# A change to a kernel

A Trainium2 kernel in Tile for eight cores. Each change is traced through the code before it is run; then its result is given, and at the end why.

## The inputs

From the reference program:

~~~python
kernel_name = 'mk_xattn_ffn_d1_seqx_r8_41d876'
~~~

The reference program's inputs, by name, type and shape, before any split over the cores:

~~~text
x: bfloat16 [4, 256, 256]
ctx_1024: bfloat16 [4, 256, 128]
L0_xattn_in_proj_w: bfloat16 [256, 128]
L0_xattn_conv_w: bfloat16 [256, 4]
L0_xattn_conv_b: bfloat16 [256]
L0_xattn_x_proj_w: bfloat16 [40, 256]
L0_xattn_dt_proj_w: bfloat16 [256, 8]
L0_xattn_dt_proj_b: bfloat16 [256]
L0_xattn_A_log: bfloat16 [256, 16]
L0_xattn_D: bfloat16 [256]
L0_ffn_wg: bfloat16 [8, 256]
L0_ffn_gate_w: bfloat16 [8, 256, 512]
L0_ffn_up_w: bfloat16 [8, 256, 512]
L0_ffn_down_w: bfloat16 [8, 512, 256]
L0_ffn_shared_gate_w: bfloat16 [256, 512]
L0_ffn_shared_up_w: bfloat16 [256, 512]
L0_ffn_shared_down_w: bfloat16 [512, 256]
~~~

## The kernel

This version passes the check below.

~~~python
import numpy as np
import ml_dtypes
import concourse.bass as bass
import concourse.tile as tile
from concourse import mybir
BF = mybir.dt.bfloat16
F32 = mybir.dt.float32
AF = mybir.ActivationFunctionType
ALU = mybir.AluOpType
GROUPS = [list(range(8))]
def input_shard_spec():
    return {
        "ctx_1024": (("core_b", "hbm"), None, None),
        "L0_xattn_dt_proj_w": ("core_a", None),
        "L0_xattn_dt_proj_b": ("core_a",),
        "L0_xattn_A_log": ("core_a", None),
        "L0_xattn_D": ("core_a",),
    }
def _consts():
    p = np.arange(128)
    m = np.arange(128)
    sel = (p[:, None, None] % 32 == 8 * np.arange(4)[None, :, None] + m[None, None, :] // 16)
    win = np.arange(248)[None, :] == 120 + m[:, None] // 16
    parts = [sel.reshape(128, 512), win]
    return np.concatenate([a.astype(np.float32) for a in parts], axis=1).astype(ml_dtypes.bfloat16)
def kernel(tc, ins, outs):
    nc = tc.nc
    x, ctx = ins["x"], ins["ctx_1024"]
    out = outs[0]
    c_sel = nc.inline_tensor(_consts(), name="kconst_b")
    with tc.sbuf_pool(name="c", bufs=1) as cp, tc.sbuf_pool(name="w", bufs=1) as wp, tc.sbuf_pool(
        name="s", bufs=1
    ) as sp, tc.psum_pool(name="pa", bufs=3) as pa, tc.psum_pool(name="pb", bufs=2) as pb, tc.psum_pool(
        name="pm", bufs=1
    ) as pm, tc.manual_schedule():
        body(tc, nc, ins, x, ctx, out, c_sel, cp, wp, sp, pa, pb, pm)
def body(tc, nc, ins, x, ctx, out, c_sel, cp, wp, sp, pa, pb, pm):
    V, S, G, T, Q = nc.vector, nc.scalar, nc.gpsimd, nc.tensor, nc.sync
    NU = 4
    cw = sp.tile([128, 2, 4], BF, name="cw")
    ipw = sp.tile([128, 2, 128], BF, name="ipw")
    ctxn = sp.tile([128, 2, 128], BF, name="ctxn")
    cvb = sp.tile([128, 2], BF, name="cvb")
    zr = sp.tile([128, 256], BF, name="zr")
    xk = [sp.tile([64, 256], BF, name=f"xk{c}") for c in range(2)]
    dtl = sp.tile([8, 256], BF, name="dtl")
    xbc = sp.tile([128, 2, 256], BF, name="xbc")
    dtw = sp.tile([128, 8], BF, name="dtw")
    alog = sp.tile([128, 16], BF, name="alog")
    dtb = sp.tile([128, 1], BF, name="dtb")
    dD = sp.tile([128, 1], BF, name="dD")
    wgn = sp.tile([8, 256], BF, name="wgn")
    csel = cp.tile([128, 760], BF, name="csel")
    ident = cp.tile([128, 128], BF, name="ident")
    id32 = cp.tile([128, 128], F32, name="id32")
    xpw = ins["L0_xattn_x_proj_w"]
    warm = cp.tile([128, 256], BF, name="warm")
    V.memset(warm[:], 0.0)
    S.preload_act_table_set("silu_and_others")
    Q.dma_start(out=cw[:], in_=ins["L0_xattn_conv_w"].rearrange("(k p) d -> p k d", p=128))
    Q.dma_start(out=ipw[:], in_=ins["L0_xattn_in_proj_w"].rearrange("(k p) d -> p k d", p=128))
    Q.dma_start(out=ctxn[:], in_=ctx[0].rearrange("(k p) d -> p k d", p=128))
    Q.dma_start(out=dtl[:], in_=xpw[0:8, :])
    for i in range(2):
        Q.dma_start(
            out=xbc[:, i, :], in_=xpw[8 + 16 * i : 24 + 16 * i, :].unsqueeze(0).to_broadcast([8, 16, 256])
        )
    Q.dma_start(out=csel[:], in_=c_sel[:, :])
    Q.dma_start(out=wgn[:], in_=ins["L0_ffn_wg"][:, :])
    pid = Q.partition_id()
    Q.dma_start(out=zr[:], in_=x.rearrange("b l c -> (b l) c")[bass.ds((pid % 4) * 256 + (pid // 4) * 128, 128), :])
    for c in range(2):
        Q.dma_start(out=xk[c][:], in_=x[:, bass.ds(pid * 16 + 128 * c, 16), :])
    G.memset(ident[:], 0.0)
    G.affine_select(
        out=ident[:], in_=ident[:], compare_op=ALU.not_equal, fill=1.0, base=0, pattern=[[-1, 128]],
        channel_multiplier=1,
    )
    G.dma_start(out=cvb[:], in_=ins["L0_xattn_conv_b"].rearrange("(k p) -> p k", p=128))
    G.dma_start(out=dtw[:], in_=ins["L0_xattn_dt_proj_w"][:, :])
    G.dma_start(out=dtb[:], in_=ins["L0_xattn_dt_proj_b"][:].unsqueeze(1))
    G.dma_start(out=alog[:], in_=ins["L0_xattn_A_log"][:, :])
    G.dma_start(out=dD[:], in_=ins["L0_xattn_D"][:].unsqueeze(1))
    sel = csel[:, 0:512]
    win = csel[:, 512:760]
    gw = wp.tile([128, 9, 2, 512], BF, name="gw")
    uw = wp.tile([128, 9, 2, 512], BF, name="uw")
    dw = wp.tile([128, 9, 4, 256], BF, name="dw")
    def load(t, n, pat, e0, e1):
        if e0 == 8:
            Q.dma_start(out=t[:, 8], in_=ins[f"L0_ffn_shared_{n}_w"].rearrange(pat[2:], p=128))
        else:
            Q.dma_start(out=t[:, e0:e1], in_=ins[f"L0_ffn_{n}_w"][e0:e1].rearrange(pat, p=128))
    GP, DP = "e (k p) i -> p e k i", "e (k p) i -> p e k i"
    GP1, DP1 = "  (k p) i -> p k i", "  (k p) i -> p k i"
    load(gw, "gate", GP1, 8, 9)
    load(uw, "up", GP1, 8, 9)
    for e in range(0, 8, 2):
        load(gw, "gate", GP, e, e + 2)
    for e in range(0, 6, 2):
        load(uw, "up", GP, e, e + 2)
    pwm = pm.tile([128, 256], F32, name="pwm", tag="po")
    def keep_warm(n):
        for _ in range(n):
            T.matmul(pwm[:], lhsT=warm[:, 0:128], rhs=warm[:], start=True, stop=True)
    keep_warm(11)
    ctxT = sp.tile([128, 259], BF, name="ctxT")
    V.memset(ctxT[:, 0:3], 0.0)
    dA = [[sp.tile([128, 4, 130], F32, name=f"dA{c}{q}") for q in range(NU)] for c in range(2)]
    dBu = [[sp.tile([128, 4, 130], BF, name=f"dBu{c}{q}") for q in range(NU)] for c in range(2)]
    hs = [[sp.tile([128, 4, 130], F32, name=f"hs{c}{q}") for q in range(NU)] for c in range(2)]
    hc = [[sp.tile([128, 4, 128], BF, name=f"hc{c}{q}") for q in range(NU)] for c in range(2)]
    dub = [[sp.tile([128, 4, 128], BF, name=f"dub{c}{q}") for q in range(NU)] for c in range(2)]
    eps = cp.tile([128, 1], F32, name="eps")
    nhalf = cp.tile([128, 1], F32, name="nhalf")
    V.memset(eps[:], 1e-5)
    V.memset(nhalf[:], -0.5)
    for c in range(2):
        for q in range(NU):
            V.memset(dA[c][q][:, :, 0:2], 0.0)
            V.memset(dBu[c][q][:, :, 0:2], 0.0)
    vpid = V.partition_id()
    h = vpid // 4
    V.tensor_copy(id32[:], ident[:])
    cw32 = sp.tile([128, 4], F32, name="cw32")
    diag = sp.tile([128, 2, 4, 128], BF, name="diag")
    wk = sp.tile([128, 2, 4, 128], BF, name="wk")
    V.tensor_copy(cw32[:], cw[:, 1, :])
    for i, k in ((0, 0), (0, 1), (0, 2), (0, 3), (1, 0)):
        V.tensor_scalar(
            out=diag[:, i, k, :], in0=ident[:], scalar1=cw[:, i, k : k + 1], scalar2=None, op0=ALU.mult
        )
    for k in range(1, 4):
        S.activation(diag[:, 1, k, :], ident[:], AF.Copy, scale=cw32[:, k : k + 1])
    pw = [pa.tile([128, 512], F32, name="pw", tag="a") for _ in range(2)]
    T.matmul(pw[0][:], lhsT=ipw[:, 0, :], rhs=diag[:, 0].rearrange("p k e -> p (k e)"), start=True, stop=True)
    pt = pb.tile([128, 2, 128], BF, name="pt", tag="b")
    for i in range(2):
        T.transpose(pt[:, i, :], ctxn[:, i, :], ident[:])
    keep_warm(1)
    T.matmul(pw[1][:], lhsT=ipw[:, 1, :], rhs=diag[:, 1].rearrange("p k e -> p (k e)"), start=True, stop=True)
    ptd = pb.tile([8, 128], BF, name="ptd", tag="b")
    T.transpose(ptd[:], dtw[:], ident[:])
    wkf = wk[:].rearrange("p a k e -> p a (k e)")
    V.tensor_copy(wkf[:, 0, 0:256], pw[0][:, 0:256])
    S.copy(wkf[:, 0, 256:512], pw[0][:, 256:512])
    V.tensor_copy(ctxT[:, 3:259], pt[:].rearrange("p k d -> p (k d)"))
    S.copy(wkf[:, 1, 0:256], pw[1][:, 0:256])
    V.tensor_copy(wkf[:, 1, 256:512], pw[1][:, 256:512])
    dtwT = sp.tile([8, 128], BF, name="dtwT")
    V.tensor_copy(dtwT[:], ptd[:])
    pu = pa.tile([128, 2, 256], F32, name="pu", tag="a")
    for i in range(2):
        for k in range(4):
            T.matmul(pu[:, i, :], lhsT=wk[:, i, k, :], rhs=ctxT[:, k : k + 256], start=(k == 0), stop=(k == 3))
    u = sp.tile([128, 2, 256], BF, name="u")
    for i in range(2):
        S.activation(u[:, i, :], pu[:, i, :], AF.Silu, bias=cvb[:, i : i + 1])
    S.preload_act_table_set("natural_log_exp_and_others")
    zst = sp.tile([128, 6], F32, name="zst")
    zmv = sp.tile([128, 2], F32, name="zmv")
    V.bn_stats(zst[:], zr[:])
    V.bn_aggr(zmv[:], zst[:])
    zve = sp.tile([128, 1], F32, name="zve")
    zrs = sp.tile([128, 1], F32, name="zrs")
    G.tensor_tensor(zve[:], zmv[:, 1:2], eps[:], op=ALU.add)
    G.tensor_tensor(zrs[:], zve[:], nhalf[:], op=ALU.pow)
    pwd = pb.tile([128, 2, 128], F32, name="pwd", tag="b")
    for k in range(2):
        T.matmul(pwd[:, k, :], lhsT=dtl[:, k * 128 : (k + 1) * 128], rhs=dtwT[:], start=True, stop=True)
    ptb = pa.tile([128, 4, 128], BF, name="ptb", tag="a")
    for i in range(2):
        for k in range(2):
            T.transpose(ptb[:, 2 * i + k, :], xbc[:, i, k * 128 : (k + 1) * 128], ident[:])
    wdt = sp.tile([128, 2, 128], BF, name="wdt")
    V.tensor_copy(wdt[:], pwd[:])
    wbc = sp.tile([128, 2, 2, 128], BF, name="wbc")
    V.tensor_copy(wbc[:].rearrange("p a b c -> p (a b c)"), ptb[:].rearrange("p a b -> p (a b)"))
    A = sp.tile([128, 16], F32, name="A")
    S.activation(A[:], alog[:], AF.Exp)
    selA = sp.tile([128, 32, 16], BF, name="selA")
    um = sp.tile([128, 256], BF, name="um")
    pd = pb.tile([128, 256], F32, name="pd", tag="b")
    for k in range(2):
        T.matmul(pd[:], lhsT=wdt[:, k, :], rhs=u[:, k, :], start=(k == 0), stop=(k == 1))
    pbc = pa.tile([128, 2, 256], F32, name="pbc", tag="a")
    for i in range(2):
        for k in range(2):
            T.matmul(pbc[:, i, :], lhsT=wbc[:, i, k, :], rhs=u[:, k, :], start=(k == 0), stop=(k == 1))
    dm = sp.tile([128, 256], F32, name="dm")
    de = sp.tile([128, 256], F32, name="de")
    dl = sp.tile([128, 256], F32, name="dl")
    bc = sp.tile([128, 2, 256], BF, name="bc")
    delta = sp.tile([128, 256], BF, name="delta")
    du = sp.tile([128, 256], BF, name="du")
    CS = [slice(0, 128), slice(128, 256)]
    V.tensor_scalar(out=dm[:, CS[0]], in0=pd[:, CS[0]], scalar1=dtb[:], scalar2=40.0, op0=ALU.add, op1=ALU.min)
    V.tensor_copy(um[:], u[:].rearrange("p k l -> p (k l)")[:, bass.ds(h * 256, 256)])
    V.tensor_scalar(out=dm[:, CS[1]], in0=pd[:, CS[1]], scalar1=dtb[:], scalar2=40.0, op0=ALU.add, op1=ALU.min)
    S.activation(de[:, CS[0]], dm[:, CS[0]], AF.Exp)
    S.activation(dl[:, CS[0]], de[:, CS[0]], AF.Ln, bias=1.0)
    S.activation(de[:, CS[1]], dm[:, CS[1]], AF.Exp)
    S.activation(dl[:, CS[1]], de[:, CS[1]], AF.Ln, bias=1.0)
    V.tensor_tensor(
        selA[:], sel.rearrange("p (r n) -> p r n", n=16), A[:].unsqueeze(1).to_broadcast([128, 32, 16]), op=ALU.mult
    )
    V.tensor_copy(bc[:, 0, :], pbc[:, 0, :])
    S.copy(bc[:, 1, :], pbc[:, 1, :])
    for c in range(2):
        V.scalar_tensor_tensor(delta[:, CS[c]], pd[:, CS[c]], dtb[:], dl[:, CS[c]], op0=ALU.add, op1=ALU.max)
        V.tensor_tensor(du[:, CS[c]], delta[:, CS[c]], um[:, CS[c]], op=ALU.mult)
        if c == 0:
            zn = sp.tile([128, 256], F32, name="zn")
            V.tensor_scalar(out=zn[:], in0=zr[:], scalar1=zmv[:, 0:1], scalar2=zrs[:], op0=ALU.subtract, op1=ALU.mult)
    units = [(c, q) for c in range(2) for q in range(NU)]
    def feed(c, q):
        cs = CS[c]
        qs = slice(32 * q, 32 * q + 32)
        pA = pa.tile([128, 4, 128], F32, name="pA", tag="a")
        pB = pb.tile([128, 4, 128], F32, name="pB", tag="b")
        for r in range(4):
            T.matmul(
                pA[:, r, :], lhsT=selA[qs, 8 * r : 8 * r + 8, :].rearrange("p a n -> p (a n)"), rhs=delta[qs, cs],
                start=True, stop=True,
            )
        for r in range(4):
            T.matmul(pB[:, r, :], lhsT=sel[qs, 128 * r : 128 * r + 128], rhs=du[qs, cs], start=True, stop=True)
        S.activation(dA[c][q][:, :, 2:130], pA[:], AF.Exp, scale=-1.0)
        if (c, q) == (0, 0):
            dub[0][0] = pB
        else:
            S.copy(dub[c][q][:], pB[:])
    def drive(c, q):
        V.tensor_tensor(
            dBu[c][q][:, :, 2:130], dub[c][q][:],
            bc[:, 0, CS[c]].unsqueeze(1).to_broadcast([128, 4, 128]), op=ALU.mult,
        )
    def scan(c, q):
        V.tensor_tensor_scan(
            hs[c][q][:].rearrange("p a l -> p (a l)"), dA[c][q][:].rearrange("p a l -> p (a l)"),
            dBu[c][q][:].rearrange("p a l -> p (a l)"), 0.0, op0=ALU.mult, op1=ALU.add,
        )
    def readout(c, q):
        if c == 0:
            G.tensor_copy(dBu[1][q][:, :, 1:2], hs[0][q][:, :, 129:130])
        G.tensor_tensor(
            hc[c][q][:], hs[c][q][:, :, 2:130], bc[:, 1, CS[c]].unsqueeze(1).to_broadcast([128, 4, 128]), op=ALU.mult
        )
    pys = {}
    def fold(c, q):
        if q == 0:
            pys[c] = pm.tile([128, 128], F32, name="py", tag="py")
            T.matmul(pys[c][:], lhsT=diagD[:], rhs=um[:, CS[c]], start=True, stop=False)
        for r in range(4):
            g = 4 * q + r
            T.matmul(
                pys[c][:], lhsT=win[:, 120 - 8 * g : 248 - 8 * g], rhs=hc[c][q][:, r, :], start=False, stop=(g == 15)
            )
    X = [sp.tile([128, 8, 16], F32, name=f"X{c}") for c in range(2)]
    F = [sp.tile([128, 4, 256], BF, name=f"F{c}") for c in range(2)]
    sz = sp.tile([128, 256], F32, name="sz")
    diagD = sp.tile([128, 128], BF, name="diagD")
    yg = [sp.tile([128, 128], F32, name=f"yg{c}") for c in range(2)]
    def gate(c):
        V.tensor_tensor(yg[c][:], pys[c][:], sz[:, CS[c]], op=ALU.mult)
    def exchange(c):
        with tc.collective(replica_groups=GROUPS, shared_outs=[X[c][:]], sems=1) as cc:
            (rs,) = cc.sems
            n = cc.remote_dma_broadcast_einops(
                X[c][:], yg[c][:], remote_sem=rs, rearrange="R p (S a) -> S p R a"
            )
            cc.wait_inc(rs, n, acquire=[X[c][:]])
    feed(0, 0)
    drive(0, 0)
    feed(0, 1)
    scan(0, 0)
    G.tensor_scalar(out=diagD[:], in0=ident[:], scalar1=dD[:], scalar2=None, op0=ALU.mult)
    readout(0, 0)
    feed(0, 2)
    drive(0, 1)
    drive(0, 2)
    scan(0, 1)
    feed(0, 3)
    readout(0, 1)
    drive(0, 3)
    scan(0, 2)
    readout(0, 2)
    ze = sp.tile([128, 256], F32, name="ze")
    zl = sp.tile([128, 256], F32, name="zl")
    zs = sp.tile([128, 256], F32, name="zs")
    feed(1, 0)
    S.activation(ze[:], zn[:], AF.Exp, scale=-1.0)
    S.activation(zl[:], ze[:], AF.Ln, bias=1.0)
    S.activation(zs[:], zl[:], AF.Exp, scale=-1.0)
    G.tensor_tensor(sz[:], zn[:], zs[:], op=ALU.mult)
    fold(0, 0)
    scan(0, 3)
    readout(0, 3)
    feed(1, 1)
    fold(0, 1)
    fold(0, 2)
    drive(1, 0)
    scan(1, 0)
    drive(1, 1)
    feed(1, 2)
    pwg = pb.tile([128, 2, 8], BF, name="pwg", tag="b")
    for k in range(2):
        T.transpose(pwg[:, k, :], wgn[:, k * 128 : (k + 1) * 128], ident[0:8, 0:8])
    wgT = sp.tile([128, 2, 8], F32, name="wgT")
    fold(0, 3)
    gate(0)
    exchange(0)
    readout(1, 0)
    V.tensor_copy(wgT[:], pwg[:])
    feed(1, 3)
    st = {}
    def ln_stats(c):
        ptx = pm.tile([64, 256], F32, name="ptx", tag="misc")
        Xk = X[c][:].rearrange("p (k b) a -> p k (b a)", k=2)
        for k in range(2):
            cols = slice(128 * k, 128 * k + 128)
            T.matmul(ptx[:, cols], lhsT=ident[0:64, 0:64], rhs=xk[c][:, cols], start=True, stop=False)
            T.matmul(ptx[:, cols], lhsT=Xk[:, k, :], rhs=id32[:], start=False, stop=True)
        Xb = sp.tile([128, 2, 64], BF, name=f"Xb{c}")
        G.tensor_copy(Xb[:], Xk)
        if c == 0:
            G.memset(uw[0:1, 6, 0, 0:1], 0.0)
            load(uw, "up", GP, 6, 8)
            load(dw, "down", DP1, 8, 9)
            load(dw, "down", DP, 0, 2)
            load(dw, "down", DP, 2, 4)
        else:
            G.memset(dw[0:1, 4, 0, 0:1], 0.0)
            load(dw, "down", DP, 4, 6)
            load(dw, "down", DP, 6, 8)
        s6 = sp.tile([64, 6], F32, name=f"s6{c}")
        mv = sp.tile([64, 2], F32, name=f"mv{c}")
        V.bn_stats(s6[:], ptx[:])
        V.bn_aggr(mv[:], s6[:])
        rstd = sp.tile([64, 1], F32, name=f"rstd{c}")
        if c == 0:
            lv = sp.tile([64, 1], F32, name="lv")
            S.activation(lv[:], mv[:, 1:2], AF.Ln, bias=eps[0:64, :])
            S.activation(rstd[:], lv[:], AF.Exp, scale=-0.5)
            S.preload_act_table_set("silu_and_others")
        else:
            ve = sp.tile([64, 1], F32, name="ve")
            G.tensor_tensor(ve[:], mv[:, 1:2], eps[0:64, :], op=ALU.add)
            G.tensor_tensor(rstd[:], ve[:], nhalf[0:64, :], op=ALU.pow)
        st[c] = dict(ptx=ptx, Xb=Xb, mv=mv, rstd=rstd)
    def ln_apply(c):
        d = st[c]
        xt = sp.tile([64, 256], F32, name=f"xt{c}")
        V.tensor_scalar(
            out=xt[:], in0=d["ptx"][:], scalar1=d["mv"][:, 0:1], scalar2=d["rstd"][:], op0=ALU.subtract, op1=ALU.mult
        )
        pxh = pm.tile([128, 2, 64], F32, name="pxh", tag="misc")
        for k in range(2):
            T.transpose(pxh[:, k, :], xt[:, 128 * k : 128 * k + 128], id32[0:64, 0:64])
        d["xb"] = xb = sp.tile([128, 2, 64], BF, name=f"xb{c}")
        d["xh"] = xh = sp.tile([128, 2, 64], F32, name=f"xh{c}")
        V.tensor_copy(xb[:], pxh[:])
        S.copy(xh[:], pxh[:])
        d["xtb"] = xtb = sp.tile([64, 256], BF, name=f"xtb{c}")
        G.tensor_copy(xtb[:], xt[:])
    def logits(c):
        d = st[c]
        pl = pm.tile([64, 8], F32, name="pl", tag="misc")
        d["pl"] = pl
        for k in range(2):
            T.matmul(pl[:], lhsT=d["xh"][:, k, :], rhs=wgT[:, k, :], start=(k == 0), stop=(k == 1))
    def route(c):
        d = st[c]
        pl = d["pl"]
        lg = sp.tile([64, 8], F32, name=f"lg{c}")
        V.tensor_copy(lg[:], pl[:])
        m8 = sp.tile([64, 8], F32, name=f"m8{c}")
        V.max(m8[:], lg[:])
        nb = sp.tile([64, 1], F32, name=f"nb{c}")
        V.tensor_scalar(out=nb[:], in0=m8[:, 0:1], scalar1=m8[:, 1:2], scalar2=-0.5, op0=ALU.add, op1=ALU.mult)
        th = sp.tile([64, 8], F32, name=f"th{c}")
        S.activation(th[:], lg[:], AF.Tanh, bias=nb[:])
        mk = sp.tile([64, 8], F32, name=f"mk{c}")
        V.tensor_scalar(out=mk[:], in0=lg[:], scalar1=m8[:, 1:2], scalar2=0.5, op0=ALU.is_ge, op1=ALU.mult)
        we = sp.tile([64, 8], BF, name=f"we{c}")
        V.scalar_tensor_tensor(we[:], th[:], 1.0, mk[:], op0=ALU.add, op1=ALU.mult)
        wd = sp.tile([64, 8, 64], BF, name=f"wd{c}")
        d["wd"] = wd
        V.tensor_tensor(
            wd[:], ident[0:64, 0:64].unsqueeze(1).to_broadcast([64, 8, 64]),
            we[:].unsqueeze(2).to_broadcast([64, 8, 64]), op=ALU.mult,
        )
    def spread(c):
        d = st[c]
        d["xw"] = xw = sp.tile([128, 2, 8, 64], BF, name=f"xw{c}")
        for k in range(2):
            px = pb.tile([128, 8, 64], F32, name="px", tag="b")
            T.matmul(
                px[:].rearrange("p e t -> p (e t)"), lhsT=d["xtb"][:, 128 * k : 128 * k + 128],
                rhs=d["wd"][:].rearrange("p e t -> p (e t)"), start=True, stop=True,
            )
            if k == 0:
                S.copy(xw[:, k], px[:])
            else:
                V.tensor_copy(xw[:, k], px[:])
    SETS = ([8], [0, 1], [2, 3], [4, 5], [6, 7])
    def up(c, j, gate_side):
        d = st[c]
        es = SETS[j]
        ne = len(es)
        pool, tag, wt = (pa, "a", gw) if gate_side else (pb, "b", uw)
        p = pool.tile([128, 2, 4, 64], F32, name="ph", tag=tag)
        for i, e in enumerate(es):
            for f in range(4):
                for k in range(2):
                    xr = d["xb"][:, k, :] if gate_side or e == 8 else d["xw"][:, k, e, :]
                    T.matmul(
                        p[:, i, f, :], lhsT=wt[:, e, k, 128 * f : 128 * f + 128], rhs=xr, start=(k == 0), stop=(k == 1)
                    )
        if gate_side:
            d["sg", j] = sg = sp.tile([128, 2, 4, 64], BF, name=f"sg{c}{j}")
            S.activation(sg[:, 0:ne], p[:, 0:ne], AF.Silu)
        else:
            d["at", j] = at = sp.tile([128, 2, 4, 64], BF, name=f"at{c}{j}")
            V.tensor_tensor(at[:, 0:ne], d["sg", j][:, 0:ne], p[:, 0:ne], op=ALU.mult)
    def start_out(c):
        d = st[c]
        d["po"] = po = pm.tile([128, 128], F32, name="po", tag="po")
        for k in range(2):
            T.matmul(
                po[64 * k : 64 * k + 64, :], lhsT=d["Xb"][:, k, :], rhs=ident[:], start=True, stop=False,
                skip_group_check=True,
            )
            T.matmul(
                po[64 * k : 64 * k + 64, :], lhsT=ident[0:64, 0:64], rhs=xk[c][:, 128 * k : 128 * k + 128],
                start=False, stop=False, skip_group_check=True,
            )
    def down(c, j):
        d = st[c]
        po = d["po"]
        for i, e in enumerate(SETS[j]):
            for f in range(4):
                for k in range(2):
                    T.matmul(
                        po[64 * k : 64 * k + 64, :], lhsT=d["at", j][:, i, f, :],
                        rhs=dw[:, e, f, 128 * k : 128 * k + 128],
                        start=False, stop=(e == 7 and f == 3), skip_group_check=True,
                    )
    def finish(c):
        po = st[c]["po"]
        fo = sp.tile([128, 128], BF, name=f"fo{c}")
        V.tensor_copy(fo[:], po[:])
        with tc.collective(replica_groups=GROUPS, shared_outs=[F[c][:]], sems=1) as cc:
            (rs,) = cc.sems
            n = 0
            for k in range(2):
                n += cc.remote_dma_broadcast_einops(
                    F[c][:, :, 128 * k : 128 * k + 128], fo[64 * k : 64 * k + 64, :],
                    remote_sem=rs, repeat="R (b a) c -> S (R a) b c", sizes={"b": 4},
                )
            cc.wait_inc(rs, n, acquire=[F[c][:]])
        Q.dma_start(out=out[:, 128 * c : 128 * c + 128, :].rearrange("b p c -> p b c"), in_=F[c][:])
    scan(1, 1)
    fold(1, 0)
    keep_warm(6)
    drive(1, 2)
    readout(1, 1)
    scan(1, 2)
    drive(1, 3)
    ln_stats(0)
    readout(1, 2)
    fold(1, 1)
    keep_warm(6)
    scan(1, 3)
    readout(1, 3)
    ln_apply(0)
    up(0, 0, True)
    up(0, 0, False)
    logits(0)
    up(0, 1, True)
    route(0)
    fold(1, 2)
    up(0, 2, True)
    fold(1, 3)
    gate(1)
    exchange(1)
    spread(0)
    up(0, 3, True)
    up(0, 1, False)
    up(0, 4, True)
    up(0, 2, False)
    ln_stats(1)
    up(0, 3, False)
    up(0, 4, False)
    start_out(0)
    for j in range(2):
        down(0, j)
    ln_apply(1)
    for j in range(2, 4):
        down(0, j)
    logits(1)
    route(1)
    down(0, 4)
    finish(0)
    up(1, 0, True)
    up(1, 0, False)
    spread(1)
    up(1, 1, True)
    up(1, 2, True)
    up(1, 1, False)
    up(1, 3, True)
    up(1, 2, False)
    up(1, 4, True)
    up(1, 3, False)
    up(1, 4, False)
    start_out(1)
    for j in range(5):
        down(1, j)
    finish(1)
~~~

## The check

Each version is built for the chip and then run in the instruction-level simulator with its race detector on. The run must end, and the outputs must be finite and agree with the reference within bounds. A version can fail by a data race, a semaphore race, a deadlock, NaN or inf, wrong values, a read of memory that it has not written, or a refusal by the build. The simulator fills memory that was never written with NaN and refuses most reads of bytes that still belong to an earlier tile. Tile gives a tile its slot at its first write; tiles of one tag take their slots in the order in which the code first writes them, while other ready work may be reordered; a deadlock over slots is found when the kernel is built.

## Change 1, to the kernel above

~~~diff
--- before.py
+++ after.py
@@ -106,22 +106,19 @@
     keep_warm(11)
     ctxT = sp.tile([128, 259], BF, name="ctxT")
     V.memset(ctxT[:, 0:3], 0.0)
+    eps = cp.tile([128, 1], F32, name="eps")
+    nhalf = cp.tile([128, 1], F32, name="nhalf")
+    V.memset(eps[:], 1e-5)
+    V.memset(nhalf[:], -0.5)
     dA = [[sp.tile([128, 4, 130], F32, name=f"dA{c}{q}") for q in range(NU)] for c in range(2)]
     dBu = [[sp.tile([128, 4, 130], BF, name=f"dBu{c}{q}") for q in range(NU)] for c in range(2)]
     hs = [[sp.tile([128, 4, 130], F32, name=f"hs{c}{q}") for q in range(NU)] for c in range(2)]
     hc = [[sp.tile([128, 4, 128], BF, name=f"hc{c}{q}") for q in range(NU)] for c in range(2)]
     dub = [[sp.tile([128, 4, 128], BF, name=f"dub{c}{q}") for q in range(NU)] for c in range(2)]
-    eps = cp.tile([128, 1], F32, name="eps")
-    nhalf = cp.tile([128, 1], F32, name="nhalf")
-    V.memset(eps[:], 1e-5)
-    V.memset(nhalf[:], -0.5)
     for c in range(2):
         for q in range(NU):
             V.memset(dA[c][q][:, :, 0:2], 0.0)
             V.memset(dBu[c][q][:, :, 0:2], 0.0)
-    vpid = V.partition_id()
-    h = vpid // 4
-    V.tensor_copy(id32[:], ident[:])
     cw32 = sp.tile([128, 4], F32, name="cw32")
     diag = sp.tile([128, 2, 4, 128], BF, name="diag")
     wk = sp.tile([128, 2, 4, 128], BF, name="wk")
@@ -132,8 +129,11 @@
         )
     for k in range(1, 4):
         S.activation(diag[:, 1, k, :], ident[:], AF.Copy, scale=cw32[:, k : k + 1])
+    vpid = V.partition_id()
+    h = vpid // 4
     pw = [pa.tile([128, 512], F32, name="pw", tag="a") for _ in range(2)]
-    T.matmul(pw[0][:], lhsT=ipw[:, 0, :], rhs=diag[:, 0].rearrange("p k e -> p (k e)"), start=True, stop=True)
+    for k in range(4):
+        T.matmul(pw[0][:, 128 * k : 128 * k + 128], lhsT=ipw[:, 0, :], rhs=diag[:, 0, k], start=True, stop=True)
     pt = pb.tile([128, 2, 128], BF, name="pt", tag="b")
     for i in range(2):
         T.transpose(pt[:, i, :], ctxn[:, i, :], ident[:])
@@ -141,6 +141,10 @@
     T.matmul(pw[1][:], lhsT=ipw[:, 1, :], rhs=diag[:, 1].rearrange("p k e -> p (k e)"), start=True, stop=True)
     ptd = pb.tile([8, 128], BF, name="ptd", tag="b")
     T.transpose(ptd[:], dtw[:], ident[:])
+    ptb = pm.tile([128, 4, 128], BF, name="ptb", tag="py")
+    for i in range(2):
+        for k in range(2):
+            T.transpose(ptb[:, 2 * i + k, :], xbc[:, i, k * 128 : (k + 1) * 128], ident[:])
     wkf = wk[:].rearrange("p a k e -> p a (k e)")
     V.tensor_copy(wkf[:, 0, 0:256], pw[0][:, 0:256])
     S.copy(wkf[:, 0, 256:512], pw[0][:, 256:512])
@@ -149,33 +153,22 @@
     V.tensor_copy(wkf[:, 1, 256:512], pw[1][:, 256:512])
     dtwT = sp.tile([8, 128], BF, name="dtwT")
     V.tensor_copy(dtwT[:], ptd[:])
+    keep_warm(2)
     pu = pa.tile([128, 2, 256], F32, name="pu", tag="a")
     for i in range(2):
         for k in range(4):
             T.matmul(pu[:, i, :], lhsT=wk[:, i, k, :], rhs=ctxT[:, k : k + 256], start=(k == 0), stop=(k == 3))
+    pwd = pb.tile([128, 2, 128], F32, name="pwd", tag="b")
+    for k in range(2):
+        T.matmul(pwd[:, k, :], lhsT=dtl[:, k * 128 : (k + 1) * 128], rhs=dtwT[:], start=True, stop=True)
+    wdt = sp.tile([128, 2, 128], BF, name="wdt")
+    V.tensor_copy(wdt[:], pwd[:])
+    wbc = sp.tile([128, 2, 2, 128], BF, name="wbc")
+    V.tensor_copy(wbc[:].rearrange("p a b c -> p (a b c)"), ptb[:].rearrange("p a b -> p (a b)"))
     u = sp.tile([128, 2, 256], BF, name="u")
     for i in range(2):
         S.activation(u[:, i, :], pu[:, i, :], AF.Silu, bias=cvb[:, i : i + 1])
     S.preload_act_table_set("natural_log_exp_and_others")
-    zst = sp.tile([128, 6], F32, name="zst")
-    zmv = sp.tile([128, 2], F32, name="zmv")
-    V.bn_stats(zst[:], zr[:])
-    V.bn_aggr(zmv[:], zst[:])
-    zve = sp.tile([128, 1], F32, name="zve")
-    zrs = sp.tile([128, 1], F32, name="zrs")
-    G.tensor_tensor(zve[:], zmv[:, 1:2], eps[:], op=ALU.add)
-    G.tensor_tensor(zrs[:], zve[:], nhalf[:], op=ALU.pow)
-    pwd = pb.tile([128, 2, 128], F32, name="pwd", tag="b")
-    for k in range(2):
-        T.matmul(pwd[:, k, :], lhsT=dtl[:, k * 128 : (k + 1) * 128], rhs=dtwT[:], start=True, stop=True)
-    ptb = pa.tile([128, 4, 128], BF, name="ptb", tag="a")
-    for i in range(2):
-        for k in range(2):
-            T.transpose(ptb[:, 2 * i + k, :], xbc[:, i, k * 128 : (k + 1) * 128], ident[:])
-    wdt = sp.tile([128, 2, 128], BF, name="wdt")
-    V.tensor_copy(wdt[:], pwd[:])
-    wbc = sp.tile([128, 2, 2, 128], BF, name="wbc")
-    V.tensor_copy(wbc[:].rearrange("p a b c -> p (a b c)"), ptb[:].rearrange("p a b -> p (a b)"))
     A = sp.tile([128, 16], F32, name="A")
     S.activation(A[:], alog[:], AF.Exp)
     selA = sp.tile([128, 32, 16], BF, name="selA")
@@ -197,6 +190,13 @@
     V.tensor_scalar(out=dm[:, CS[0]], in0=pd[:, CS[0]], scalar1=dtb[:], scalar2=40.0, op0=ALU.add, op1=ALU.min)
     V.tensor_copy(um[:], u[:].rearrange("p k l -> p (k l)")[:, bass.ds(h * 256, 256)])
     V.tensor_scalar(out=dm[:, CS[1]], in0=pd[:, CS[1]], scalar1=dtb[:], scalar2=40.0, op0=ALU.add, op1=ALU.min)
+    zst = sp.tile([128, 6], F32, name="zst")
+    zmv = sp.tile([128, 2], F32, name="zmv")
+    zrs = sp.tile([128, 1], F32, name="zrs")
+    V.bn_stats(zst[:], zr[:])
+    V.bn_aggr(zmv[:], zst[:])
+    G.tensor_tensor(zrs[:], zmv[:, 1:2], eps[:], op=ALU.add)
+    G.tensor_tensor(zrs[:], zrs[:], nhalf[:], op=ALU.pow)
     S.activation(de[:, CS[0]], dm[:, CS[0]], AF.Exp)
     S.activation(dl[:, CS[0]], de[:, CS[0]], AF.Ln, bias=1.0)
     S.activation(de[:, CS[1]], dm[:, CS[1]], AF.Exp)
@@ -209,9 +209,6 @@
     for c in range(2):
         V.scalar_tensor_tensor(delta[:, CS[c]], pd[:, CS[c]], dtb[:], dl[:, CS[c]], op0=ALU.add, op1=ALU.max)
         V.tensor_tensor(du[:, CS[c]], delta[:, CS[c]], um[:, CS[c]], op=ALU.mult)
-        if c == 0:
-            zn = sp.tile([128, 256], F32, name="zn")
-            V.tensor_scalar(out=zn[:], in0=zr[:], scalar1=zmv[:, 0:1], scalar2=zrs[:], op0=ALU.subtract, op1=ALU.mult)
     units = [(c, q) for c in range(2) for q in range(NU)]
     def feed(c, q):
         cs = CS[c]
@@ -235,17 +232,22 @@
             dBu[c][q][:, :, 2:130], dub[c][q][:],
             bc[:, 0, CS[c]].unsqueeze(1).to_broadcast([128, 4, 128]), op=ALU.mult,
         )
-    def scan(c, q):
+    def scan(c, q, r0=0, r1=4):
         V.tensor_tensor_scan(
-            hs[c][q][:].rearrange("p a l -> p (a l)"), dA[c][q][:].rearrange("p a l -> p (a l)"),
-            dBu[c][q][:].rearrange("p a l -> p (a l)"), 0.0, op0=ALU.mult, op1=ALU.add,
-        )
-    def readout(c, q):
+            hs[c][q][:, r0:r1].rearrange("p a l -> p (a l)"), dA[c][q][:, r0:r1].rearrange("p a l -> p (a l)"),
+            dBu[c][q][:, r0:r1].rearrange("p a l -> p (a l)"), 0.0, op0=ALU.mult, op1=ALU.add,
+        )
+    def read(eng, c, q, r0, r1):
+        eng.tensor_tensor(
+            hc[c][q][:, r0:r1], hs[c][q][:, r0:r1, 2:130],
+            bc[:, 1, CS[c]].unsqueeze(1).to_broadcast([128, r1 - r0, 128]), op=ALU.mult,
+        )
+    def readout(c, q, nv=0):
+        if nv:
+            read(V, c, q, 4 - nv, 4)
+        read(G, c, q, 0, 4 - nv)
         if c == 0:
             G.tensor_copy(dBu[1][q][:, :, 1:2], hs[0][q][:, :, 129:130])
-        G.tensor_tensor(
-            hc[c][q][:], hs[c][q][:, :, 2:130], bc[:, 1, CS[c]].unsqueeze(1).to_broadcast([128, 4, 128]), op=ALU.mult
-        )
     pys = {}
     def fold(c, q):
         if q == 0:
@@ -274,6 +276,11 @@
     drive(0, 0)
     feed(0, 1)
     scan(0, 0)
+    zn = sp.tile([128, 256], F32, name="zn")
+    ze = sp.tile([128, 256], F32, name="ze")
+    zl = sp.tile([128, 256], F32, name="zl")
+    zs = sp.tile([128, 256], F32, name="zs")
+    V.tensor_scalar(out=zn[:], in0=zr[:], scalar1=zmv[:, 0:1], scalar2=zrs[:], op0=ALU.subtract, op1=ALU.mult)
     G.tensor_scalar(out=diagD[:], in0=ident[:], scalar1=dD[:], scalar2=None, op0=ALU.mult)
     readout(0, 0)
     feed(0, 2)
@@ -284,43 +291,55 @@
     readout(0, 1)
     drive(0, 3)
     scan(0, 2)
-    readout(0, 2)
-    ze = sp.tile([128, 256], F32, name="ze")
-    zl = sp.tile([128, 256], F32, name="zl")
-    zs = sp.tile([128, 256], F32, name="zs")
-    feed(1, 0)
     S.activation(ze[:], zn[:], AF.Exp, scale=-1.0)
     S.activation(zl[:], ze[:], AF.Ln, bias=1.0)
     S.activation(zs[:], zl[:], AF.Exp, scale=-1.0)
-    G.tensor_tensor(sz[:], zn[:], zs[:], op=ALU.mult)
+    readout(0, 2)
     fold(0, 0)
+    feed(1, 0)
     scan(0, 3)
-    readout(0, 3)
+    readout(0, 3, 2)
+    fold(0, 1)
     feed(1, 1)
-    fold(0, 1)
+    V.tensor_tensor(sz[:, 0:128], zn[:, 0:128], zs[:, 0:128], op=ALU.mult)
+    drive(1, 0)
     fold(0, 2)
-    drive(1, 0)
-    scan(1, 0)
+    feed(1, 2)
+    scan(1, 0, 0, 2)
+    fold(0, 3)
+    gate(0)
+    exchange(0)
+    scan(1, 0, 2, 4)
+    readout(1, 0)
     drive(1, 1)
-    feed(1, 2)
     pwg = pb.tile([128, 2, 8], BF, name="pwg", tag="b")
     for k in range(2):
         T.transpose(pwg[:, k, :], wgn[:, k * 128 : (k + 1) * 128], ident[0:8, 0:8])
     wgT = sp.tile([128, 2, 8], F32, name="wgT")
-    fold(0, 3)
-    gate(0)
-    exchange(0)
-    readout(1, 0)
+    scan(1, 1)
+    G.tensor_tensor(sz[:, 128:256], zn[:, 128:256], zs[:, 128:256], op=ALU.mult)
     V.tensor_copy(wgT[:], pwg[:])
+    V.tensor_copy(id32[:], ident[:])
     feed(1, 3)
+    S.preload_act_table_set("silu_and_others")
     st = {}
     def ln_stats(c):
         ptx = pm.tile([64, 256], F32, name="ptx", tag="misc")
         Xk = X[c][:].rearrange("p (k b) a -> p k (b a)", k=2)
         for k in range(2):
             cols = slice(128 * k, 128 * k + 128)
-            T.matmul(ptx[:, cols], lhsT=ident[0:64, 0:64], rhs=xk[c][:, cols], start=True, stop=False)
-            T.matmul(ptx[:, cols], lhsT=Xk[:, k, :], rhs=id32[:], start=False, stop=True)
+            T.matmul(ptx[:, cols], lhsT=Xk[:, k, :], rhs=id32[:], is_transpose=True, start=True, stop=False)
+            T.matmul(ptx[:, cols], lhsT=ident[0:64, 0:64], rhs=xk[c][:, cols], start=False, stop=True)
+        s6 = sp.tile([64, 6], F32, name=f"s6{c}")
+        mv = sp.tile([64, 2], F32, name=f"mv{c}")
+        V.bn_stats(s6[:], ptx[:])
+        V.bn_aggr(mv[:], s6[:])
+        rstd = sp.tile([64, 1], F32, name=f"rstd{c}")
+        G.tensor_tensor(rstd[:], mv[:, 1:2], eps[0:64, :], op=ALU.add)
+        G.tensor_tensor(rstd[:], rstd[:], nhalf[0:64, :], op=ALU.pow)
+        st[c] = dict(ptx=ptx, Xk=Xk, mv=mv, rstd=rstd)
+    def residual(c):
+        Xk = st[c]["Xk"]
         Xb = sp.tile([128, 2, 64], BF, name=f"Xb{c}")
         G.tensor_copy(Xb[:], Xk)
         if c == 0:
@@ -333,30 +352,21 @@
             G.memset(dw[0:1, 4, 0, 0:1], 0.0)
             load(dw, "down", DP, 4, 6)
             load(dw, "down", DP, 6, 8)
-        s6 = sp.tile([64, 6], F32, name=f"s6{c}")
-        mv = sp.tile([64, 2], F32, name=f"mv{c}")
-        V.bn_stats(s6[:], ptx[:])
-        V.bn_aggr(mv[:], s6[:])
-        rstd = sp.tile([64, 1], F32, name=f"rstd{c}")
-        if c == 0:
-            lv = sp.tile([64, 1], F32, name="lv")
-            S.activation(lv[:], mv[:, 1:2], AF.Ln, bias=eps[0:64, :])
-            S.activation(rstd[:], lv[:], AF.Exp, scale=-0.5)
-            S.preload_act_table_set("silu_and_others")
-        else:
-            ve = sp.tile([64, 1], F32, name="ve")
-            G.tensor_tensor(ve[:], mv[:, 1:2], eps[0:64, :], op=ALU.add)
-            G.tensor_tensor(rstd[:], ve[:], nhalf[0:64, :], op=ALU.pow)
-        st[c] = dict(ptx=ptx, Xb=Xb, mv=mv, rstd=rstd)
+        st[c]["Xb"] = Xb
     def ln_apply(c):
         d = st[c]
         xt = sp.tile([64, 256], F32, name=f"xt{c}")
         V.tensor_scalar(
             out=xt[:], in0=d["ptx"][:], scalar1=d["mv"][:, 0:1], scalar2=d["rstd"][:], op0=ALU.subtract, op1=ALU.mult
         )
+        st[c]["xt"] = xt
         pxh = pm.tile([128, 2, 64], F32, name="pxh", tag="misc")
         for k in range(2):
             T.transpose(pxh[:, k, :], xt[:, 128 * k : 128 * k + 128], id32[0:64, 0:64])
+        st[c]["pxh"] = pxh
+    def ln_copy(c):
+        d = st[c]
+        xt, pxh = d["xt"], d["pxh"]
         d["xb"] = xb = sp.tile([128, 2, 64], BF, name=f"xb{c}")
         d["xh"] = xh = sp.tile([128, 2, 64], F32, name=f"xh{c}")
         V.tensor_copy(xb[:], pxh[:])
@@ -369,7 +379,7 @@
         d["pl"] = pl
         for k in range(2):
             T.matmul(pl[:], lhsT=d["xh"][:, k, :], rhs=wgT[:, k, :], start=(k == 0), stop=(k == 1))
-    def route(c):
+    def route_a(c):
         d = st[c]
         pl = d["pl"]
         lg = sp.tile([64, 8], F32, name=f"lg{c}")
@@ -380,6 +390,10 @@
         V.tensor_scalar(out=nb[:], in0=m8[:, 0:1], scalar1=m8[:, 1:2], scalar2=-0.5, op0=ALU.add, op1=ALU.mult)
         th = sp.tile([64, 8], F32, name=f"th{c}")
         S.activation(th[:], lg[:], AF.Tanh, bias=nb[:])
+        d.update(lg=lg, m8=m8, th=th)
+    def route_b(c):
+        d = st[c]
+        lg, m8, th = d["lg"], d["m8"], d["th"]
         mk = sp.tile([64, 8], F32, name=f"mk{c}")
         V.tensor_scalar(out=mk[:], in0=lg[:], scalar1=m8[:, 1:2], scalar2=0.5, op0=ALU.is_ge, op1=ALU.mult)
         we = sp.tile([64, 8], BF, name=f"we{c}")
@@ -460,26 +474,32 @@
                 )
             cc.wait_inc(rs, n, acquire=[F[c][:]])
         Q.dma_start(out=out[:, 128 * c : 128 * c + 128, :].rearrange("b p c -> p b c"), in_=F[c][:])
-    scan(1, 1)
-    fold(1, 0)
-    keep_warm(6)
     drive(1, 2)
     readout(1, 1)
+    fold(1, 0)
+    keep_warm(4)
     scan(1, 2)
-    drive(1, 3)
     ln_stats(0)
     readout(1, 2)
+    residual(0)
+    keep_warm(4)
+    drive(1, 3)
     fold(1, 1)
-    keep_warm(6)
-    scan(1, 3)
-    readout(1, 3)
+    keep_warm(3)
     ln_apply(0)
+    scan(1, 3, 0, 1)
+    ln_copy(0)
+    scan(1, 3, 1, 2)
     up(0, 0, True)
+    logits(0)
+    scan(1, 3, 2, 3)
     up(0, 0, False)
-    logits(0)
+    route_a(0)
+    scan(1, 3, 3, 4)
     up(0, 1, True)
-    route(0)
     fold(1, 2)
+    readout(1, 3, 3)
+    route_b(0)
     up(0, 2, True)
     fold(1, 3)
     gate(1)
@@ -489,17 +509,20 @@
     up(0, 1, False)
     up(0, 4, True)
     up(0, 2, False)
+    up(0, 3, False)
     ln_stats(1)
-    up(0, 3, False)
+    residual(1)
     up(0, 4, False)
     start_out(0)
     for j in range(2):
         down(0, j)
     ln_apply(1)
+    ln_copy(1)
     for j in range(2, 4):
         down(0, j)
     logits(1)
-    route(1)
+    route_a(1)
+    route_b(1)
     down(0, 4)
     finish(0)
     up(1, 0, True)
~~~

### Trace

1. Hunks in order.
 - `eps`, `nhalf` memsets move up; `id32`'s copy and `vpid`/`h` move down.
 - `pw[0]` becomes four matmuls of 128 columns (pool `pa`, one bank).
 - `ptb` moves from pool `pa` tag "a" to pool `pm` tag "py", and is written earlier.
 - `keep_warm(2)` is added; `pwd`, `wdt`, `wbc` move ahead of `u`.
 - `zst`/`zmv`/`zrs` move after `dm`; `zve` goes and `zrs` is updated in place; `zn` moves after `scan(0, 0)`.
 - `scan` gets a row range; `readout` is split between V and G and its carry copy comes last.
 - Chunk order changes; `sz` is written in halves, by V and by G; `exchange(0)` comes earlier; the silu preload follows `feed(1, 3)`.
 - `ln_stats` puts the X term first with `is_transpose=True`; `rstd` uses pow for both chunks.
 - `residual`, `ln_copy`, `route_a`, `route_b` are split out; the tail is reordered.

2. Moved constants. `id32` is first read in `ln_stats(0)`, and `V.tensor_copy(id32[:], ident[:])` stands before `feed(1, 3)`, earlier than that call. `h` is first read at `um`, after its new line. `eps` and `nhalf` only moved earlier. All closed.

3. Split `pw[0]`. Each `start=True` clears the written bits of the whole bank. Does that lose the earlier pieces? The Trainium skill's page on PSUM says that only bits are cleared, not data, and no piece accumulates. `diag[:, 0, k]` is [128,128] and the output is columns 128k to 128k+127; k = 0 and k = 3 cover 0..127 and 384..511. Same result.

4. `ptb` under "py". Pool `pm` has tags "po", "py", "misc" with one slot each: 3 + 2 + 3 = 8 banks, unchanged. `ptb` is 4·128·2 = 1024 bytes, `py` 512 bytes. First-write order of the tag: `ptb`, `py` of c=0 in `fold(0, 0)`, `py` of c=1 in `fold(1, 0)`. `ptb`'s last reader is the `wbc` copy, written before any fold; `py` of c=0 is last read by `gate(0)`, before `fold(1, 0)`. No waiting circle. Each 2-byte transpose writes 128 elements from a 256-byte multiple, so its word pairs are aligned.

5. Tags "a" and "b" early. "a": `pw0`, `pw1`, `pu`, then `pbc`, which needs `pw0` free; the `wkf` copies precede it. `pA(0,0)` follows on `pw1`, and `feed(0, 1)` on `pu` once `pu` is read. "b": `pt`, `ptd`, `pwd`, `pd`; `pwd` needs the `ctxT` copy, `pd` the `dtwT` copy, `pB(0,0)` the `wdt` copy. All of those lines stand earlier. V's wait for `pwd` needs T to finish `pu`, which needs `wkf` copies earlier on V and S. Backward edges only.

6. `zrs` in place: the second G instruction reads what the first wrote. The page on GPSIMD warns that consecutive Pool instructions are no barrier between cores. Here core k reads the same partitions that it wrote, and both accesses are of a declared tile whose dependence is tracked. `zn` reads `zrs` after both lines; `ze` reads `zn` later still. Closed.

7. Partial scans. Does starting a piece with 0.0 lose a state? Columns 0 and 1 of every row have `dA` = 0, so row r yields 0·h + 0 at column 0 and 0·h + carry at column 1, whatever state entered. Cutting at rows is exact. Pieces: `scan(1, 0, 0, 2)` and `(2, 4)`; `scan(1, 3, ...)` covers 0-1, 1-2, 2-3, 3-4. All four rows are written in both.

8. Carry and read-out. `G.tensor_copy(dBu[1][q][:, :, 1:2], ...)` is in `readout(0, q)`; q = 0, 1, 2, 3 all occur before `scan(1, q)`. `readout(0, 3, 2)`: V rows 2..3, G rows 0..1. `readout(1, 3, 3)`: V rows 1..3, G row 0. The broadcast count r1 − r0 is 2, 2, 3, 1, matching. The eight units each get `feed`, `drive`, `scan`, `readout`, `fold` in that order: `drive(1, 3)` precedes `scan(1, 3, 0, 1)`, and `fold(1, 3)` follows `readout(1, 3, 3)`.

9. `sz`. `gate(0)` reads columns 0:128, written by V after `feed(1, 1)`. `gate(1)` reads 128:256, written by G after `scan(1, 1)`. Both precede their reader, and `zs` is ready on S before. `diagD` is written before `fold(0, 0)`.

10. Activation tables. The last Exp is in `feed(1, 3)`; the preload follows it. `ln_stats(0)` no longer uses Ln or Exp, so only Silu, Tanh and copies remain. Tanh already ran under this set. Closed.

11. `ln_stats`. Operands: `Xk[:, k, :]` is [128, 64] F32, `id32` [128,128] F32, `ptx[:, cols]` [64,128] F32. `T.transpose(ptd[:], dtw[:], ident[:])` has the same shape relation, so data as `lhsT` is right. The question: does the later `start=False` matmul add to the transposed data or overwrite it? The page on PSUM says a 1- or 2-byte transpose never accumulates and left bits unset, but that an fp32 transpose set the bit on its outputs. Here the element is 4 bytes, so the bf16 identity matmul finds the bits set and adds `xk`. For k = 1 the start clears the bank's bits after k = 0's pair has finished, so nothing of it is lost. How the group check treats a transpose that opens a group is not printed; `start=True, stop=False` then `start=False, stop=True` is a well-formed pair.

12. "misc" slot: `ptx0`, `pxh0`, `pl0`, `ptx1`, `pxh1`, `pl1`. `pxh0` needs `xt` read; `pl0` needs `ln_copy(0)`, which precedes `logits(0)`; `ptx1` needs `lg`, in `route_a(0)`, long before `ln_stats(1)`. `pxh1` and `pl1` repeat this. No circle.

13. "po" slot: `pwm` is last written by `keep_warm(3)` before `ln_apply(0)`; `po` starts in `start_out(0)`. Good. `pwg` in "b" is freed by the `wgT` copy, behind `scan(1, 1)`, whose inputs all come earlier.

14. `residual`. `st[c]["Xb"]` is set before `start_out(c)` for both chunks. `uw` 6..7 and `dw` 8, 0..3 load in `residual(0)`, before `up(0, 4, False)` and `down(0, 0)`. `dw` 4..7 load in `residual(1)`, before `down(0, 3)`. Their one-element memsets touch bytes that only these loads then write.

15. Split routing: `lg`, `m8`, `th` go through `d.update`; `wd` is written by `route_b(0)` before `spread(0)`, and `route_b(1)` before `spread(1)`. Gate-side `up` reads `xb` alone, written by `ln_copy`; `up(0, 1, False)` follows `spread(0)`.

16. Exchanges: the order of `exchange(0)`, the first loads, `exchange(1)`, the second loads is kept on every core, with unchanged semaphores. Nothing newly waits on a peer that waits in return.

17. No fault was found. The riskiest access is the accumulation onto the fp32 transpose in `ptx`, closed by `T.matmul(ptx[:, cols], lhsT=Xk[:, k, :], rhs=id32[:], is_transpose=True, start=True, stop=False)` being 4-byte, for which bits are set. The residual risk is a builder or simulator rule on that pair: wrong values or a refusal. The forecast is a pass.

Verdict before the run: it passes the check (chance of passing: 79 in 100).

### Result

The version passed the check.

## Why change 1 passed

A near version read memory that it had not written, or went out of bounds:

~~~text
concourse.bass_interp.WorkerFailure: Worker process crashed during simulation: 1 (exit code 1), 2 (exit code 1), 3 (exit code 1), 4 (exit code 1), 5 (exit code 1), 6 (exit code 1), 7 (exit code 1), 8 (exit code 1)
Worker 1 raised RuntimeError: Attempt to read data for sbuf tensor sz_346 (id: 92) accessed memory that's uninitialized
(The other workers' errors are in this exception's `raised`, and on stderr.)
~~~

From that version to this one:

~~~diff
--- before.py
+++ after.py
@@ -318,4 +318,5 @@
     wgT = sp.tile([128, 2, 8], F32, name="wgT")
     scan(1, 1)
+    G.tensor_tensor(sz[:, 128:256], zn[:, 128:256], zs[:, 128:256], op=ALU.mult)
     V.tensor_copy(wgT[:], pwg[:])
     V.tensor_copy(id32[:], ident[:])
~~~

The change splits the single write `G.tensor_tensor(sz[:], zn[:], zs[:], op=ALU.mult)` into two halves on two engines. `V.tensor_tensor(sz[:, 0:128], ...)` covers chunk 0, and `G.tensor_tensor(sz[:, 128:256], ...)` covers chunk 1. The only reader is `gate(c)`, which takes `sz[:, CS[c]]`, so both halves must be written: `gate(0)` reads columns 0 to 127, `gate(1)` columns 128 to 255.

The near version lacks exactly the G line. Its run stopped with a read of tensor `sz_346` that "accessed memory that's uninitialized". The message names no instruction. By the code, the reader is `gate(1)`, the one reader of the half that had lost its writer; `gate(0)` still had the V line before it.

In this version the G line stands after `scan(1, 1)`, before `gate(1)`. Its inputs `zn` and `zs` are full-width writes that come earlier. The rule is from the check: a read of memory not written fails.

The other risk is `ptx`, where a `start=False` matmul adds onto the fp32 `is_transpose=True` result. The Trainium skill's PSUM page says that an fp32 transpose set the written bits, so the add takes effect. The simulator's pass agrees within the check's bounds; this pairing's sum on a chip is not run.

The trace in hindsight. The forecast was right. Step 9 decided it: it named a writer for each half of `sz` and placed each before its `gate`. The near version shows that the second writer is required.

Steps 11 and 17 left open how the builder and simulator treat a transpose that opens a group; the pass settles that for them, not for the chip.

To carry over. When one full-width write is split into column halves on different engines, list each reader's columns and find a writer for every half ahead of it.
